# A change to a kernel

A Trainium2 kernel in Tile. Each change is traced through the code before it is run; then its result is given, and at the end why.

## The inputs

From the reference program:

~~~python
kernel_name = 'mk_decoder_preln_d1_seqx_r8_5eba38'
~~~

The reference program's inputs, by name, type and shape:

~~~text
x: float32 [2, 256, 512]
ctx_4096: float32 [2, 512, 512]
L0_attn_norm_w: float32 [512]
L0_attn_in_proj_w: float32 [18560, 512]
L0_attn_conv_w: float32 [10240, 4]
L0_attn_conv_b: float32 [10240]
L0_attn_dt_bias: float32 [128]
L0_attn_A_log: float32 [128]
L0_attn_Dp: float32 [128]
L0_attn_gnorm_w: float32 [8192]
L0_attn_out_proj_w: float32 [512, 8192]
L0_xattn_x1_scale: float32 [1]
L0_xattn_x1_zp: float32 [1]
L0_xattn_x2_scale: float32 [1]
L0_xattn_x2_zp: float32 [1]
L0_ffn_W: float32 [512, 512]
L0_ffn_b: float32 [512]
L0_ffn_A: float32 [512, 32]
L0_ffn_Bmat: float32 [32, 512]
L0_ffn_LiMEs: float32 [8, 32]
~~~

## The kernel

This version passes the check below. Parts that the changes do not touch are left out, as marked.

~~~python
from contextlib import ExitStack
import concourse.bass as bass
import concourse.tile as tile
from concourse import bass_isa, mybir
from concourse._compat import with_exitstack
F32 = mybir.dt.float32
AF = mybir.ActivationFunctionType
ALU = mybir.AluOpType
AX = mybir.AxisListType
PSUM = bass.MemoryType.PSUM
P = 128
NB = 2
NT = 4
T = NT * P
S = T // NB
D = 512
KD = D // P
NG = 8
GJ = 8
HD = 64
DI = NG * GJ * P
NE = 8
RANK = 32
NA = T // 2
NR = T + NB * P
WARMUP = 20
ROUND = 12582912.0
GATE0, HID0, B0, C0, DT0 = 0, 64, 128, 136, 144
def power(nc, pool, var, n, name):
    r0 = pool.tile([P, n], F32, tag="rs_r0", name=f"r0_{name}")
    ex = pool.tile([P, n], F32, tag="rs_ex", name=f"ex_{name}")
    nc.gpsimd.memset(ex[:], -0.5)
    nc.gpsimd.tensor_tensor(r0[:], var, ex[:], ALU.pow)
    return r0
def newton(nc, pool, out, r0, var, n, name):
    t0 = pool.tile([P, n], F32, tag="rs_t0", name=f"t0_{name}")
    nc.vector.tensor_tensor(t0[:], r0[:], r0[:], ALU.mult)
    nc.vector.tensor_tensor(t0[:], t0[:], var, ALU.mult)
    nc.vector.tensor_scalar(t0[:], t0[:], -0.5, 1.5, ALU.mult, ALU.add)
    nc.vector.tensor_tensor(out, r0[:], t0[:], ALU.mult)
# ... lines 41 to 66 left out
):
    nc = tc.nc
    manual = {mybir.EngineType.PE, mybir.EngineType.Pool, mybir.EngineType.DVE, mybir.EngineType.Activation}
    ctx.enter_context(tc.manual_schedule(engines=manual))
    const = ctx.enter_context(tc.tile_pool(name="const", bufs=1))
    wpool = ctx.enter_context(tc.tile_pool(name="weights", bufs=4))
    small = ctx.enter_context(tc.tile_pool(name="small", bufs=2))
    loaded = []
    def load_w(*rows, name):
        w = wpool.tile([P, 2, KD, P], F32, tag="w", name=name)
        if rows[1] == rows[0] + 1:
            ins = nc.sync.dma_start(out=w[:], in_=in_w[rows[0] : rows[0] + 2].rearrange("r p k o -> p r k o"))
        else:
            for n, r in enumerate(rows):
                ins = nc.sync.dma_start(out=w[:, n], in_=in_w[r])
        loaded.append(ins)
        return w
    acc = const.tile([P, NT, D], F32, name="acc")
# ... lines 85 to 87 left out
    ones = const.tile([P, P], F32, name="ones")
    ramp = const.tile([P, P], F32, name="ramp")
    ident = const.tile([P, P], F32, name="ident")
    nw = const.tile([P, KD], F32, name="nw")
    nc.sync.dma_start(out=nw[:], in_=norm_w)
    dtb = const.tile([P, 1], F32, name="dtb")
    alog = const.tile([P, 1], F32, name="alog")
    cw = const.tile([P, 80, 4], F32, name="cw")
    cb = const.tile([P, 80], F32, name="cb")
    gw = const.tile([P, NG * GJ], F32, name="gw")
    dsk = const.tile([P, NG * GJ], F32, name="dsk")
    sc = const.tile([P, 4], F32, name="sc")
    rsc = const.tile([P, 4], F32, name="rsc")
    hT = const.tile([P, KD, T], F32, name="hT")
    dt = const.tile([P, NT, P], F32, name="dt")
    dram = ctx.enter_context(tc.tile_pool(name="scratch", bufs=1, space=bass.MemoryType.DRAM))
    decays = dram.tile([P, NR], F32, name="decays")
    kvq = dram.tile([NB * 2, P, 2, D], F32, name="kvq")
    main = ctx.enter_context(ExitStack())
    ps_y = main.enter_context(tc.tile_pool(name="ps_y", bufs=1, space=PSUM))
    ps_misc = main.enter_context(tc.tile_pool(name="ps_misc", bufs=1, space=PSUM))
    ps_seed = main.enter_context(tc.tile_pool(name="ps_seed", bufs=1, space=PSUM))
    ps_out = main.enter_context(tc.tile_pool(name="ps_out", bufs=1, space=PSUM))
    pool = main.enter_context(tc.tile_pool(name="main", bufs=2))
    proj = ctx.enter_context(ExitStack())
    ps_proj = proj.enter_context(tc.tile_pool(name="ps_proj", bufs=2, space=PSUM))
    seed = ps_seed.tile([P, T], F32, tag="seed", name="seed")
    nc.vector.memset(ones[:], 1.0)
    nc.vector.tensor_tensor_scan(ramp[:], ones[:], ones[:], 0.0, ALU.mult, ALU.add)
    rowno = ps_misc.tile([P, P], F32, tag="misc", name="rowno")
    nc.tensor.matmul(rowno[:], ramp[0:1, :], ones[0:1, :], start=True, stop=True)
    nc.vector.tensor_tensor(ident[:], rowno[:], ramp[:], ALU.is_equal)
    warmup = ps_out.tile([P, P], F32, tag="po", name="warmup")
    for n in range(WARMUP):
        nc.tensor.matmul(warmup[:], ones[:], ones[:], start=True, stop=True)
    with ExitStack() as first:
        pro = first.enter_context(tc.tile_pool(name="pro", bufs=1))
        wdt = pool.tile([P, KD, P], F32, tag="conv", name="wdt")
        nc.sync.dma_start(out=wdt[:], in_=in_w[DT0])
        for to, of in ((dtb, dt_bias.rearrange("(h o) -> h o", o=1)), (alog, a_log.rearrange("(h o) -> h o", o=1))):
            nc.sync.dma_start(out=to[:], in_=of)
        mv = small.tile([P, NT, 2], F32, name="mv", bufs=1)
        for t in range(NT):
            st = pro.tile([P, 6], F32, tag="st", name=f"st_{t}", bufs=2)
            nc.vector.bn_stats(st[:], acc[:, t, :])
            nc.vector.bn_aggr(mv[:, t, :], st[:])
        both = pro.tile([P, NT], F32, name="both")
        nc.vector.tensor_scalar(both[:], mv[:, :, 1], 1.0 + 1e-5, 1e-10, ALU.mult, ALU.add)
        rboth = pro.tile([P, NT], F32, name="rboth")
        r0 = pro.tile([P, NT], F32, name="r0_both")
# ... lines 138 to 140 left out
        xh = [wpool.tile([P, 2, D], F32, tag="w", name=f"xh_{n}") for n in range(2)]
        pts = []
        for b in range(NB):
# ... lines 144 to 148 left out
            if b == 0:
                halves = [
                    ps.tile([P, 2, S], F32, tag=tag, name=f"pt_0_{tag}")[:]
                    for ps, tag in ((ps_misc, "misc"), (ps_y, "py"))
                ]
            else:
                halves = [
                    ps_proj.tile([P, 2, T], F32, tag="xy", name=f"pt_1_{h}")[:, 0, :].rearrange("p (k s) -> p k s", k=2)
# ... lines 157 to 164 left out
        pdt = ps_out.tile([P, T], F32, tag="po", name="pdt")
# ... lines 166 to 174 left out
        nega = pro.tile([P, 1], F32, name="nega")
        nc.scalar.activation(nega[:], alog[:], AF.Exp)
        nc.vector.tensor_scalar(nega[:], nega[:], -1.0, None, ALU.mult)
        soft0, soft1, soft2 = (
            wpool.tile([P, 4 * T], F32, tag="wo", name=f"soft_{n}", bufs=3) for n in range(3)
# ... lines 180 to 183 left out
        nc.scalar.activation(e, e, AF.Exp, scale=-1.0)
# ... lines 185 to 190 left out
        nc.scalar.activation(within, dth, AF.Exp, scale=nega[:])
        zeros = pro.tile([P, P], F32, name="zeros")
# ... lines 193 to 205 left out
    def dt_by_tokens():
        ptd = ps_y.tile([P, NT, P], F32, tag="py", name="ptd")
        for t in range(NT):
            nc.tensor.transpose(ptd[:, t, :], dth[:, t * P : (t + 1) * P], ident[:])
        nc.vector.tensor_copy(dt[:], ptd[:])
    res = {}
    def residual(n):
        if n == 0:
            res["var"] = small.tile([P, NT], F32, name="vare", bufs=1)
            nc.vector.tensor_scalar(res["var"][:], mv[:, :, 1], 1e-5, None, ALU.add)
            res["r0"] = power(nc, small, res["var"][:], NT, "l0")
        elif n == 1:
            res["rstd"] = small.tile([P, NT], F32, name="rstd_l0", bufs=1)
            newton(nc, small, res["rstd"][:], res["r0"], res["var"][:], NT, "l0")
        else:
            t = n - 2
            x1 = pool.tile([P, D], F32, tag="conv", name=f"x1_{t}")
            nc.vector.tensor_scalar(
                x1[:], acc[:, t, :], mv[:, t, 0:1], res["rstd"][:, t : t + 1], ALU.subtract, ALU.mult
            )
            nc.gpsimd.tensor_tensor(acc[:, t, :], acc[:, t, :], x1[:], ALU.add)
    def quantise(n):
        b, m = divmod(n, 2)
        w = wpool.tile([P, 2, D], F32, tag="w", name=f"kvin_{n}")
        nc.sync.dma_start(
            out=w[:], in_=ctx_kv[b, 2 * m * P : (2 * m + 2) * P].rearrange("(k p) n -> p k n", p=P)
        )
        yield
        nc.scalar.activation(w[:], w[:], AF.Relu, bias=sc[:, 3:4], scale=rsc[:, 2:3])
        yield
        nc.vector.tensor_scalar(w[:], w[:], 255.0, ROUND, ALU.min, ALU.add)
        nc.vector.tensor_scalar(w[:], w[:], ROUND, sc[:, 3:4], ALU.subtract, ALU.subtract)
        nc.sync.dma_start(out=kvq[n], in_=w[:])
        yield
# ... lines 240 to 243 left out
    hs = const.tile([P, 4, KD // 2, S], F32, name="hs")
    t1, t2, t3, t4 = (hs[:, n] for n in range(4))
    def sum_inputs():
        nc.gpsimd.tensor_tensor(t1, h00, h01, ALU.subtract)
        nc.gpsimd.tensor_tensor(t2, h11, t1, ALU.add)
        nc.gpsimd.tensor_tensor(t3, h11, h01, ALU.subtract)
        nc.gpsimd.tensor_tensor(t4, t2, h10, ALU.subtract)
    def project(pp, w):
        for k in range(KD):
            nc.tensor.matmul(pp, w[:, k, :], hT[:, k, :], start=(k == 0), stop=(k == KD - 1))
    def multiply(out, w, h):
        for k in range(KD // 2):
            nc.tensor.matmul(out, w[:, k, :], h[:, k, :], start=(k == 0), stop=(k == KD // 2 - 1))
    def by_batch(ap):
        return ap.rearrange("p (b s) -> p b s", b=NB)
    class Conv:
        def __init__(self, dst, pv, c, name):
            self.dst, self.pv, self.c = dst, pv, c
            self.a = pool.tile([P, T], F32, tag="conv", name=f"conv_{name}")
            nc.scalar.activation(
                by_batch(self.a[:]), pv, AF.Identity, bias=cb[:, c : c + 1], scale=cw[:, c, 3:4]
            )
        def taps(self):
            av, pv, c = by_batch(self.a[:]), self.pv, self.c
            for d in range(1, 4):
                nc.vector.scalar_tensor_tensor(
                    av[:, :, d:],
                    pv[:, :, : S - d],
                    cw[:, c, 3 - d : 4 - d],
                    av[:, :, d:],
                    ALU.mult,
                    ALU.add,
                )
        def finish(self):
            self.taps()
            nc.scalar.activation(self.dst, self.a[:], AF.Silu)
    class Tile:
        def __init__(self, c):
            self.c, self.plain = c, c <= GJ
            self.lT, self.mT = [], []
    def load_tile(c):
        z = Tile(c)
        z.w = wpool.tile([P, 2, KD, P], F32, tag="w", name=f"w_{c}")
        for n, r in enumerate((HID0 + c, GATE0 + c)):
            loaded.append(nc.sync.dma_start(out=z.w[:, n], in_=in_w[r]))
        z.dec = load_decays(c)
        return z
    def sum_weights(z):
        if not z.plain:
            a11, a12, a21, a22 = (z.w[:, r, h, :] for r in range(2) for h in (lo, hi))
            s = pool.tile([P, 3, KD // 2, P], F32, tag="ws", name=f"ws_{z.c}")
            s1, s2, s4 = (s[:, n] for n in range(3))
            s3 = a21
            nc.gpsimd.tensor_tensor(s1, a21, a22, ALU.add)
            nc.gpsimd.tensor_tensor(s2, s1, a11, ALU.add)
            nc.gpsimd.tensor_tensor(s3, a21, a11, ALU.add)
            nc.gpsimd.tensor_tensor(s4, s2, a12, ALU.add)
            z.a11, z.a12, z.a22, z.s1, z.s2, z.s3, z.s4 = a11, a12, a22, s1, s2, s3, s4
    def begin(z):
        z.xy = ps_proj.tile([P, 2, T], F32, tag="xy", name=f"xy_{z.c}")
        if z.plain:
            for n in range(2):
                project(z.xy[:, n, :], z.w[:, n])
            return
        z.halves = [z.xy[:, n, half] for n in range(2) for half in (slice(0, S), slice(S, T))]
        x0, x1, y0, y1 = z.halves
        multiply(x0, z.a11, h00)
        multiply(x1, z.s2, t2)
        multiply(y0, z.s1, t1)
        multiply(y1, z.s3, t3)
    def copy_first(z):
        if not z.plain:
            z.u = pool.tile([P, 2, S], F32, tag="u", name=f"u_{z.c}")
            nc.scalar.copy(z.u[:, 0], z.halves[0])
    def sum_begun(z):
        if not z.plain:
            z.v = pool.tile([P, 2, S], F32, tag="v", name=f"v_{z.c}", bufs=1)
            _, x1, _, y1 = z.halves
            u0, u1 = z.u[:, 0], z.u[:, 1]
            y = z.xy[:, 1, :].rearrange("p (n s) -> p n s", n=2)
            nc.vector.tensor_tensor(u1, x1, u0, ALU.subtract)
            nc.vector.tensor_tensor(z.v[:], y, z.u[:, 1:2].to_broadcast([P, 2, S]), ALU.subtract)
            nc.vector.tensor_tensor(u1, z.v[:, 0], y1, ALU.add)
    def complete(z):
        if not z.plain:
            _, x1, y0, y1 = z.halves
            multiply(x1, z.a12, h10)
            multiply(y0, z.s4, h11)
            multiply(y1, z.a22, t4)
    def sum_complete(z):
        if not z.plain:
            x1 = z.halves[1]
            y = z.xy[:, 1, :].rearrange("p (n s) -> p n s", n=2)
            nc.vector.tensor_tensor(x1, x1, z.u[:, 0], ALU.add)
            nc.vector.tensor_tensor(y, y, z.v[:], ALU.add)
    def start_conv(z):
        z.hid = pool.tile([P, T], F32, tag="hid", name=f"hid_{z.c}", bufs=2)
        flat = z.xy[:].rearrange("p n s -> p (n s)")
        z.conv = Conv(z.hid[:], by_batch(flat[:, 0:T] if z.plain else flat[:, S : S + T]), z.c, f"h_{z.c}")
    def gates(z, half):
        if half == 0:
            z.gate = pool.tile([P, T], F32, tag="gate", name=f"gate_{z.c}", bufs=2)
        cols = slice(half * S, (half + 1) * S)
        if not z.plain:
            nc.scalar.activation(z.gate[:, cols], (z.halves[3], z.u[:, 1])[half], AF.Silu, scale=-1.0)
        elif half == 0:
            nc.scalar.activation(z.gate[:], z.xy[:, 1, :], AF.Silu)
    def load_bc(g):
        return load_w(B0 + g, C0 + g, name=f"wbc_{g}")
    def project_state(g, n, wbc, pp):
        tag = ("bT", "cT")[n]
        project(pp, wbc[:, n])
        sT = pool.tile([P, T], F32, tag=tag, name=f"{tag}_{g}", bufs=1)
        return sT, Conv(sT[:], by_batch(pp), 64 + 8 * n + g, f"{tag}_{g}")
    def project_b(g, wbc):
        return project_state(g, 0, wbc, ps_out.tile([P, T], F32, tag="po", name=f"b_{g}")[:])
    def project_c(g, wbc):
        ps, tag = (ps_out, "po") if g == 1 else (ps_misc, "misc")
        return project_state(g, 1, wbc, ps.tile([P, T], F32, tag=tag, name=f"c_{g}")[:])
    def inside(g, bT, cT):
        pcb = ps_misc.tile([P, NT, P], F32, tag="misc", name=f"pcb_{g}")
        for t in range(NT):
            tok = slice(t * P, (t + 1) * P)
            nc.tensor.matmul(pcb[:, t, :], bT[:, tok], cT[:, tok], start=True, stop=True)
        inner = pool.tile([P, NT + NB, P], F32, tag="inner", name=f"inner_{g}")
        nc.scalar.copy(inner[:, 0:NT, :], pcb[:])
        return inner
    def between(g, bT, cT, inner, bank):
        ps, tag = bank
        pcr = ps.tile([P, NB, P], F32, tag=tag, name=f"pcr_{g}")
        for b in range(NB):
            tok0 = slice(b * S, b * S + P)
            tok1 = slice(b * S + P, (b + 1) * S)
            nc.tensor.matmul(pcr[:, b, :], bT[:, tok0], cT[:, tok1], start=True, stop=True)
        nc.scalar.copy(inner[:, NT : NT + NB, :], pcr[:])
    def load_decays(c):
        decs = []
        for n in range(2):
            dec = pool.tile([P, NR], F32, tag="dec", name=f"dec_{c}_{n}", bufs=5)
            loads.append(
                nc.sync.dma_start(out=dec[:], in_=decays[2 * c + n].partition_broadcast(P))
            )
            decs.append(dec)
        return decs
    def by_tokens(z):
        c = z.c
        pht = ps_misc.tile([P, NT, 2, HD], F32, tag="misc", name=f"pht_{c}")
        for t in range(NT):
            nc.tensor.transpose(
                pht[:, t].rearrange("p h d -> p (h d)"), z.hid[:, t * P : (t + 1) * P], ident[:]
            )
        z.hc = pool.tile([P, NT, 2, HD], F32, tag="hc", name=f"hc_{c}", bufs=2)
        nc.vector.tensor_tensor(
            z.hc[:],
            pht[:],
            dt[:, :, 2 * c : 2 * c + 2].unsqueeze(3).to_broadcast([P, NT, 2, HD]),
            ALU.mult,
        )
    def decayed(z, n):
        dec = z.dec[n]
        lT = pool.tile([P, NT + NB, P], F32, tag="lT", name=f"lT_{z.c}_{n}", bufs=4)
        nc.vector.tensor_tensor_scan(
            lT[:, 0:NT, :].rearrange("p t i -> p (t i)"), dec[:, 0:T], seed[:], 0.0, ALU.mult, ALU.add
        )
        for b in range(NB):
            nc.scalar.mul(lT[:, NT + b, :], dec[:, T + b * P : T + (b + 1) * P], lT[:, 2 * b, P - 1 : P])
        z.lT.append(lT)
    def weighted(z, n, inner):
        m = pool.tile([P, NT + NB, P], F32, tag="mT", name=f"mT_{z.c}_{n}", bufs=4)
        nc.gpsimd.tensor_tensor(m[:], z.lT[n][:], inner[:], ALU.mult)
        z.mT.append(m)
    def heads(z):
        z.py = ps_y.tile([P, T], F32, tag="py", name=f"py_{z.c}")
# ... lines 417 to 427 left out
    def gated(z, sqsum, yw):
        c, hid, gate, py = z.c, z.hid, z.gate, z.py
        y = pool.tile([P, T], F32, tag="y", name=f"y_{c}", bufs=1)
        nc.vector.scalar_tensor_tensor(
            py[:], hid[:], dsk[:, c : c + 1], py[:], ALU.mult, ALU.add
        )
        nc.vector.tensor_tensor(y[:], py[:], gate[:], ALU.mult)
        if c % GJ == 0:
            nc.scalar.activation(sqsum[:], y[:], AF.Square)
        else:
            sq = pool.tile([P, T], F32, tag="sq", name=f"sq_{c}", bufs=1)
            nc.scalar.activation(sq[:], y[:], AF.Square)
            nc.gpsimd.tensor_tensor(sqsum[:], sqsum[:], sq[:], ALU.add)
        nc.scalar.mul(yw, y[:], gw[:, c : c + 1])
    def norm(o):
        g = o.g
        pss = ps_misc.tile([P, NT], F32, tag="misc", name=f"pss_{g}")
        for t in range(NT):
            nc.tensor.matmul(
                pss[:, t : t + 1], o.sqsum[:, t * P : (t + 1) * P], ones[:, 0:1], start=True, stop=True
            )
        var = small.tile([P, NT], F32, tag="var", name=f"var_{g}")
        nc.vector.tensor_scalar(var[:], pss[:], 1.0 / (GJ * P), 1e-5, ALU.mult, ALU.add)
        def middle():
            o.r0 = power(nc, small, var[:], NT, f"g{g}")
        def end():
            o.rstd = small.tile([P, NT], F32, tag="rstd", name=f"rstd_{g}")
            newton(nc, small, o.rstd[:], o.r0, var[:], NT, f"g{g}")
        return middle, end
    class Out:
        def __init__(self, g):
            self.g, self.plain = g, g == NG - 1
            self.yw, self.wo, self.s1, self.t1, self.banks = [], [], [], [], []
    def new_yw(o):
        o.yw.append(pool.tile([P, 2, T], F32, tag="yw", name=f"yw_{o.g}_{len(o.yw)}", bufs=8))
    def left(o, r, h):
        return [w[:, h, r * S : (r + 1) * S] for w in o.yw]
    def right(o, h, n):
        cols = slice(n * (D // 2), (n + 1) * (D // 2))
        return [w[:, i, h, cols] for w in o.wo for i in range(2)]
    def load_wo(o):
        for m in range(2):
            w = wpool.tile([P, 2, 2, D], F32, tag="wo", name=f"wo_{o.g}_{m}", bufs=3)
            r0 = (o.g * GJ + 4 * m) * P
            nc.sync.dma_start(
                out=w[:], in_=out_w[r0 : r0 + 4 * P].rearrange("(i h p) o -> p i h o", p=P, h=2)
            )
            o.wo.append(w)
    def sum_s1s3(o, k):
        w = o.yw[k]
        s1 = pool.tile([P, S], F32, tag="s1", name=f"s1_{o.g}_{k}", bufs=5)
        nc.gpsimd.tensor_tensor(s1[:], w[:, 0, S:T], w[:, 1, S:T], ALU.add)
        nc.gpsimd.tensor_tensor(w[:, 0, S:T], w[:, 0, 0:S], w[:, 0, S:T], ALU.subtract)
        o.s1.append(s1[:])
    def sum_s2(o, k):
        w = o.yw[k]
        nc.gpsimd.tensor_tensor(w[:, 0, 0:S], o.s1[k], w[:, 0, 0:S], ALU.subtract)
    def sum_s4(o, k):
        w = o.yw[k]
        nc.gpsimd.tensor_tensor(w[:, 1, 0:S], w[:, 1, 0:S], w[:, 0, 0:S], ALU.subtract)
    def sum_t1(o, m):
        w = o.wo[m]
        t1 = pool.tile([P, 2, S], F32, tag="t1", name=f"t1_{o.g}_{m}")
        nc.gpsimd.tensor_tensor(t1[:], w[:, :, 0, S:D], w[:, :, 0, 0:S], ALU.subtract)
        o.t1.append(t1)
    def sum_t2(o, m):
        w = o.wo[m]
        nc.gpsimd.tensor_tensor(w[:, :, 0, 0:S], w[:, :, 1, S:D], o.t1[m][:], ALU.subtract)
    def sum_t3(o, m):
        w = o.wo[m]
        nc.gpsimd.tensor_tensor(w[:, :, 0, S:D], w[:, :, 1, S:D], w[:, :, 0, S:D], ALU.subtract)
    def sum_t4(o, m):
        w = o.wo[m]
        nc.gpsimd.tensor_tensor(w[:, :, 1, 0:S], w[:, :, 0, 0:S], w[:, :, 1, 0:S], ALU.subtract)
    usual_sums = {
        4 - GJ: [(sum_s1s3, 0)],
        6 - GJ: [(sum_s1s3, 1)],
        0: [(sum_s1s3, 2)],
        2: [(sum_s1s3, 3), (sum_t1, 0), (sum_t1, 1)],
        3: [(sum_s2, 0), (sum_s2, 1), (sum_s2, 2), (sum_s2, 3), (sum_t2, 0), (sum_t2, 1)],
        4: [(sum_t3, 0), (sum_t3, 1)],
# ... lines 509 to 511 left out
    turns_of_sums = [usual_sums] * (NG - 1)
    def block(o, lhs, rhs, name):
        o.po = ps_out.tile([P, 2, S], F32, tag="po", name=f"{name}_{o.g}")
        for t in range(2):
            for k in range(GJ // 2):
                nc.tensor.matmul(
                    o.po[:, t, :], lhs[k][:, t * P : (t + 1) * P], rhs[k], start=(k == 0), stop=(k == GJ // 2 - 1)
                )
    def add_block(o, r, n):
        cols = slice(n * (D // 2), (n + 1) * (D // 2))
        for t in range(2):
            tt = 2 * r + t
            nc.vector.scalar_tensor_tensor(
                acc[:, tt, cols], o.po[:, t, :], o.rstd[:, tt : tt + 1], acc[:, tt, cols], ALU.mult, ALU.add
            )
    def seventh(o, m):
        sub, add = ALU.subtract, ALU.add
        early = o.g == NG - 2
        if m == 0:
            block(o, left(o, 0, 0), right(o, 0, 0), "m1")
            o.u = pool.tile([P, 2, S], F32, tag="ou", name=f"ou_{o.g}", bufs=1)
            nc.scalar.copy(o.u[:], o.po[:])
        elif m == 1:
            block(o, left(o, 0, 1), right(o, 1, 0), "m2")
            middle, end = norm(o)
            nc.vector.tensor_tensor(o.po[:], o.po[:], o.u[:], add)
            middle()
            return lambda: (end(), add_block(o, 0, 0))
        elif m == 2:
            block(o, left(o, 0, 0), right(o, 0, 0), "m6")
            nc.vector.tensor_tensor(o.u[:], o.po[:], o.u[:], add)
            if early:
                nc.vector.tensor_tensor(o.u4[:], o.u4[:], o.u[:], add)
        elif m == 3:
            block(o, o.s1, [t[:, i] for t in o.t1 for i in range(2)], "m5")
            o.u4 = pool.tile([P, 2, S], F32, tag="ou4", name=f"ou4_{o.g}", bufs=1)
            if early:
                nc.scalar.copy(o.u4[:], o.po[:])
            else:
                nc.vector.tensor_tensor(o.u4[:], o.po[:], o.u[:], add)
        elif m == 4:
            block(o, left(o, 1, 0), right(o, 0, 1), "m7")
            nc.vector.tensor_tensor(o.u[:], o.po[:], o.u[:], add)
            nc.vector.tensor_tensor(o.po[:], o.po[:], o.u4[:], add)
            add_block(o, 1, 1)
        elif m == 5:
            block(o, left(o, 0, 1), right(o, 1, 1), "m3")
            nc.vector.tensor_tensor(o.po[:], o.po[:], o.u4[:], add)
            add_block(o, 0, 1)
        else:
            block(o, left(o, 1, 1), right(o, 1, 0), "m4")
            nc.vector.tensor_tensor(o.po[:], o.u[:], o.po[:], sub)
            add_block(o, 1, 0)
        return lambda: None
    def project_out(o, t, tiles):
        for j in tiles:
            nc.tensor.matmul(
                o.banks[t],
                o.yw[j // 2][:, j % 2, t * P : (t + 1) * P],
                o.wo[j // 4][:, j // 2 % 2, j % 2, :],
                start=(j == 0),
                stop=(j == GJ - 1),
            )
    def add_out(o, t):
        nc.vector.scalar_tensor_tensor(
            acc[:, t, :], o.banks[t], o.rstd[:, t : t + 1], acc[:, t, :], ALU.mult, ALU.add
        )
    last = main.enter_context(tc.tile_pool(name="last", bufs=1))
    fa = last.tile([P, KD, RANK], F32, name="fa")
    lim = last.tile([NE, RANK], F32, name="lim")
    limT = last.tile([RANK, NE], F32, name="limT")
    fb8 = last.tile([P, NE], F32, name="fb8")
    s12 = last.tile([P, 1], F32, name="s12")
    mzp = last.tile([P, 1], F32, name="mzp")
    mhalf = last.tile([P, 1], F32, name="mhalf")
    warm = last.tile([P, 1], F32, name="warm")
    kv, ends = [], {}
    def load_small():
        for n, to in enumerate((gw,)):
            nc.sync.dma_start(out=to[:], in_=gnorm_w)
        for half in range(2):
            nc.sync.dma_start(
                out=dsk[half * HD : (half + 1) * HD, :], in_=d_skip[half].partition_broadcast(HD)
            )
        for n, a in enumerate((x1_scale, x1_zp, x2_scale, x2_zp)):
            nc.sync.dma_start(out=sc[:, n : n + 1], in_=a.partition_broadcast(P))
        nc.sync.dma_start(out=fa[:], in_=ffn_a.rearrange("(k p) r -> p k r", p=P))
        nc.sync.dma_start(out=lim[:], in_=limes)
        nc.sync.dma_start(out=limT[:], in_=limes_t)
        nc.sync.dma_start(out=fb8[:], in_=ffn_b[0:NE].partition_broadcast(P))
    def scales():
        nc.vector.reciprocal(rsc[:, 0:1], sc[:, 0:1])
        nc.vector.reciprocal(rsc[:, 2:3], sc[:, 2:3])
        nc.vector.tensor_tensor(s12[:], sc[:, 0:1], sc[:, 2:3], ALU.mult)
        nc.gpsimd.memset(mhalf[:], -0.5)
    def load_last():
        fbm = pool.tile([P, D], F32, tag="cT", name="fbm", bufs=1)
        ends["fbm"] = fbm
        nc.sync.dma_start(out=fbm[0:RANK, :], in_=ffn_bm)
        nc.sync.dma_start(out=fbm[RANK : RANK + 1, :], in_=ffn_b.rearrange("(o d) -> o d", o=1))
        for n in range(2 * NB):
            w = wpool.tile([P, 2, D], F32, tag="w", name=f"kv_{n}")
            nc.sync.dma_start(out=w[:], in_=kvq[n])
            kv.append(w)
        ends["wf"] = wpool.tile([P, KD, D], F32, tag="wo", name="wf", bufs=3)
        nc.sync.dma_start(out=ends["wf"][:], in_=ffn_w.rearrange("(k p) o -> p k o", p=P))
    class Rows:
        def __init__(self, t):
            self.t, self.acc = t, acc[:, t, :]
        def stats(self, name):
            t = self.t
            st = small.tile([P, 6], F32, tag="t_st", name=f"st_{name}_{t}")
            nc.vector.bn_stats(st[:], self.acc)
            self.mv = small.tile([P, 2], F32, tag="t_mv", name=f"mv_{name}_{t}", bufs=4)
            nc.vector.bn_aggr(self.mv[:], st[:])
            self.var = small.tile([P, 1], F32, tag="t_var", name=f"var_{name}_{t}", bufs=4)
            nc.vector.tensor_scalar(self.var[:], self.mv[:, 1:2], 1e-5, None, ALU.add)
            self.r0 = small.tile([P, 1], F32, tag="t_r0", name=f"r0_{name}_{t}", bufs=4)
            nc.gpsimd.tensor_tensor(self.r0[:], self.var[:], mhalf[:], ALU.pow)
        def scaled(self, name, scale):
            t = self.t
            t0 = small.tile([P, 1], F32, tag="t_t0", name=f"t0_{name}_{t}")
            nc.vector.scalar_tensor_tensor(t0[:], self.r0[:], self.r0[:], self.var[:], ALU.mult, ALU.mult)
            nc.vector.tensor_scalar(t0[:], t0[:], -0.5, 1.5, ALU.mult, ALU.add)
            r = small.tile([P, 1], F32, tag="t_r", name=f"r_{name}_{t}")
            if scale is None:
                nc.vector.tensor_tensor(r[:], self.r0[:], t0[:], ALU.mult)
            else:
                nc.vector.scalar_tensor_tensor(r[:], self.r0[:], t0[:], scale, ALU.mult, ALU.mult)
            self.x = pool.tile([P, D], F32, tag="hid", name=f"x_{name}_{t}", bufs=2)
            nc.vector.tensor_scalar(self.x[:], self.acc, self.mv[:, 0:1], r[:], ALU.subtract, ALU.mult)
        def quantise(self):
            x = self.x
            nc.scalar.activation(x[:], x[:], AF.Relu, bias=sc[:, 1:2])
            nc.vector.tensor_scalar(x[:], x[:], 255.0, ROUND, ALU.min, ALU.add)
            nc.vector.tensor_scalar(x[:], x[:], ROUND, sc[:, 1:2], ALU.subtract, ALU.subtract)
        def transpose(self, name, tag, bufs):
            ps, bank = ((ps_misc, "misc"), (ps_y, "py"))[self.t % 2]
            self.pt = ps.tile([P, KD, P], F32, tag=bank, name=f"pt_{name}_{self.t}")
            for k in range(KD):
                nc.tensor.transpose(self.pt[:, k, :], self.x[:, k * P : (k + 1) * P], ident[:])
            self.xT = pool.tile([P, KD, P], F32, tag=tag, name=f"xT_{name}_{self.t}", bufs=bufs)
            nc.scalar.copy(self.xT[:], self.pt[:])
        def product(self, bank, of, stop=True, ks=range(KD)):
            for k in ks:
                nc.tensor.matmul(bank, self.xT[:, k, :], of(k), start=(k == 0), stop=(stop and k == KD - 1))
    rows = [Rows(t) for t in range(NT)]
    def bank(name):
        return ends["ps"].tile([P, T], F32, tag="bank", name=name)[:]
    def context(t):
        rows[t].pq = bank(f"pq_{t}")
        rows[t].product(rows[t].pq, lambda k: kv[2 * (t // 2) + k // 2][:, k % 2, :])
    def add_context(t):
        nc.vector.scalar_tensor_tensor(acc[:, t, :], rows[t].pq, s12[:], acc[:, t, :], ALU.mult, ALU.add)
    sel = last.tile([P, 2, NB, NE], F32, name="sel")
    def odd(ap):
        return ap.rearrange("p (a two) -> p a two", two=2)[:, :, 1]
    def begin_select():
        ends["pa"] = ps_seed.tile([P, 2, NB, NE], F32, tag="seed", name="pa")
        ends["zT"] = pool.tile([P, T], F32, tag="sqsum", name="zT", bufs=1)
        ends["zp"] = pool.tile([P, T], F32, tag="bT", name="zp", bufs=1)
        nc.gpsimd.memset(ends["zp"][RANK : RANK + 1, :], 1.0)
    def select(t):
        xT, pa, zT, wf = rows[t].xT, ends["pa"], ends["zT"], ends["wf"]
        pz = ps_out.tile([RANK, P], F32, tag="po", name=f"pz_{t}")
# ... lines 677 to 681 left out
        part = slice(half * HD, (half + 1) * HD)
# ... lines 683 to 686 left out
    def select_delta(t):
        b, half = divmod(t, 2)
        part = slice(half * HD, (half + 1) * HD)
        tok = slice(t * P, (t + 1) * P)
        nc.tensor.matmul(
            ends["pa"][part, 1, b, :], odd(ends["zT"][0:RANK, tok]), limT[:], start=True, stop=True
        )
    def feed_forward(t, ks=range(KD)):
        if ks[0] == 0:
            rows[t].pf = bank(f"pf_{t}")
        rows[t].product(rows[t].pf, lambda k: ends["wf"][:, k, :], stop=False, ks=ks)
    def weights_of_experts():
# ... lines 699 to 703 left out
        mx = last.tile([P, 2], F32, name="mx")
        nc.vector.tensor_reduce(mx[:], sel[:], AX.XY, ALU.max, apply_absolute_value=True)
        mall = last.tile([P, 2], F32, name="mall")
# ... lines 707 to 709 left out
        lo = last.tile([P, NB, NE], F32, name="lo")
        nc.vector.tensor_scalar(lo[:], sel[:, 0], mall[:, 0:1], None, ALU.mult)
        nc.vector.scalar_tensor_tensor(lo[:], sel[:, 1], mall[:, 1:2], lo[:], ALU.mult, ALU.add)
        def each(ap):
            return ap.unsqueeze(2).to_broadcast([P, NB, NE])
        red = last.tile([P, NB], F32, name="red")
# ... lines 716 to 721 left out
        top = last.tile([P, NB, NE], F32, name="top")
        for b in range(NB):
            nc.vector.max(top[:, b, :], lo[:, b, :])
        mk = last.tile([P, NB, NE], F32, name="mk")
# ... lines 726 to 735 left out
    def experts(lo):
        zT, zp, fbm = (ends[n] for n in ("zT", "zp", "fbm"))
        pwT = ps_misc.tile([NE, NA], F32, tag="misc", name="pwT")
# ... lines 739 to 741 left out
        wT = last.tile([NE, NA], F32, name="wT")
        nc.vector.tensor_copy(wT[:], pwT[:])
        pmx = ps_y.tile([RANK, NA], F32, tag="py", name="pmx")
# ... lines 745 to 757 left out
        for t in range(NT):
            pf = rows[t].pf
            out_t = pool.tile([P, D], F32, tag="lT", name=f"out_{t}", bufs=4)
            nc.vector.tensor_tensor(out_t[:], acc[:, t, :], pf, ALU.add)
            nc.sync.dma_start(out=out[t * P : (t + 1) * P, :], in_=out_t[:])
    outs = [Out(g) for g in range(NG)]
    ends_of = []
    def finish(z):
        g, j = divmod(z.c, GJ)
        o = outs[g]
        heads(z)
        if j == 0:
            o.sqsum = pool.tile([P, T], F32, tag="sqsum", name=f"sqsum_{g}", bufs=1)
        if j % 2 == 0:
            new_yw(o)
        gated(z, o.sqsum, o.yw[-1][:, j % 2, :])
    usual = {1: 0, 2: 1, 4: 2, 5: 3, 6: 4, 7: 5, 8: 6}
    turns = [usual] * (NG - 2) + [{1: 0, 2: 1, 3: 3, 4: 2, 5: 4, 6: 5, 7: 6}]
    inner = {}
    NTILE = NG * GJ
    last_o = outs[NG - 1]
    sum_inputs()
    tiles = [load_tile(0)]
    wbc = load_bc(0)
    nc.sync.dma_start(out=cw[:], in_=conv_w)
    nc.sync.dma_start(out=cb[:], in_=conv_b)
    load_small()
    states, convs = {}, {}
    for c in range(NTILE + 2):
        g, j = divmod(c, GJ)
        z = tiles[c] if c < NTILE else None
        z1 = tiles[c - 1] if 1 <= c <= NTILE else None
        z2 = tiles[c - 2] if c >= 2 else None
        if z:
            begin(z)
        if c + 1 < NTILE:
            tiles.append(load_tile(c + 1))
            sum_weights(tiles[c + 1])
        if z1:
            sum_complete(z1)
        while ends_of:
            ends_of.pop()()
        q, part = divmod(c - 7, GJ)
        if 0 <= q < 2 * NB and part <= 2:
            if part == 0:
                part_of_context = quantise(q)
            next(part_of_context)
        if z1:
            start_conv(z1)
            gates(z1, 0)
        if z:
            copy_first(z)
        if c > 1 and z1:
            decayed(z1, 0)
            weighted(z1, 0, inner[z1.c // GJ])
        if c == 1:
            convs.pop(1).finish()
        if z1:
            gates(z1, 1)
            z1.conv.finish()
        if z:
            sum_begun(z)
        if 1 in convs:
            convs.pop(1).finish()
        for o, turn in ((outs[g] if z else None, j - GJ), (outs[g - 1], j)):
            if o and 0 <= o.g <= g and not o.plain:
                for stage, n in turns_of_sums[o.g].get(turn, ()):
                    stage(o, n)
        if c > 1 and z1:
            decayed(z1, 1)
            weighted(z1, 1, inner[z1.c // GJ])
        if c == 1:
            inner[0] = inside(0, states[0], states[1])
            between(0, states[0], states[1], inner[0], (ps_y, "py"))
            nc.vector.tensor_copy(seed[:].rearrange("p (t i) -> p t i", t=NT), ident[:].unsqueeze(1).to_broadcast([P, NT, P]))
            for n in range(2):
                decayed(z1, n)
            for n in range(2):
                weighted(z1, n, inner[0])
        if z and j == 6 and g + 1 < NG:
            inner[g + 1] = inside(g + 1, states[0], states[1])
        if z and j == 7 and g + 1 < NG:
            between(g + 1, states[0], states[1], inner[g + 1], (ps_misc, "misc"))
        if c == NTILE or (0 < g < NG and j == 1):
            with tc.issue_after(loads[7].ins):
                load_wo(outs[g - 1])
        for o, turn in ((outs[g - 1], j), (outs[g - 2], j + GJ)):
            if 0 <= o.g < g and not o.plain and turn in turns[o.g]:
                ends_of.append(seventh(o, turns[o.g][turn]))
        if c >= NTILE:
            if c == NTILE:
                proj.close()
                ends["ps"] = main.enter_context(tc.tile_pool(name="ps_tail", bufs=4, space=PSUM))
            if c == NTILE:
                last_o.banks.append(ps_out.tile([P, T], F32, tag="po", name="po_0")[:])
                project_out(last_o, 0, range(6))
            else:
                last_o.banks += [bank(f"po_{t}") for t in range(1, NT)]
                project_out(last_o, 1, range(6))
                project_out(last_o, 2, range(2))
        if c == 0:
            states[0], conv_b = project_b(0, wbc)
            dt_by_tokens()
        if z2:
            finish(z2)
        if z and j == 3 and g + 1 < NG:
            states[0], conv_b = project_b(g + 1, wbc)
        if z1:
            by_tokens(z1)
        if c == 0 or (z and j == 3 and g + 1 < NG):
            conv_b.finish()
        if z:
            complete(z)
        if 2 <= c < GJ:
            residual(c - 2)
        if c == 1:
            scales()
        if z and j == 1 and g + 1 < NG:
            wbc = load_bc(g + 1)
        if c == NTILE - 1:
            load_last()
        if c == 0 or c == 4 or (z and j == 3 and 0 < g < NG - 1):
            states[1], convs[1] = project_c(g + 1 if c else 0, wbc)
    project_out(last_o, 0, range(6, 7))
    project_out(last_o, 2, range(2, 6))
    middle, end = norm(last_o)
    middle()
# ... lines 885 to 946 left out
def kernel(**inputs):
# ... lines 948 to 982 left out
    for name, v in operands:
        v = np.ascontiguousarray(v)
        arrays[f"in_{name}"] = v
        args.append(
            nc.dram_tensor(f"in_{name}", v.shape, mybir.dt.from_np(v.dtype), kind="ExternalInput").ap()
        )
    args.append(nc.dram_tensor("out_0", (T, D), F32, kind="ExternalOutput").ap())
# ... lines 990 to 994 left out
~~~

## The check

Each version is built for the chip and then run in the instruction-level simulator with its race detector on. The run must end, and the outputs must be finite and agree with the reference within bounds. A version can fail by a data race, a semaphore race, a deadlock, NaN or inf, wrong values, a read of memory that it has not written, or a refusal by the build. The simulator fills memory that was never written with NaN and refuses most reads of bytes that still belong to an earlier tile. Tile gives a tile its slot at its first write; tiles of one tag take their slots in the order in which the code first writes them, while other ready work may be reordered; a deadlock over slots is found when the kernel is built. The race detector takes semaphore waits and drains, with what follows from them, as order. Queue order serves between TensorE's matmuls and transposes, except in the row-tile case below; on another engine it does not order a compute instruction's write after an earlier compute instruction's read, whatever the distance. It also counts as data races, when nothing orders them, two engines on one PSUM bank and 32-partition quadrant, reads included; two matmuls from different row tiles of one tiling mode into one bank and quadrant; and two Pool instructions in which different Q7 cores both read or both write the same 16 partitions, the cores being counted from each operand's start partition. A wait on an engine's compute instruction covers its earlier compute instructions. Most reads of SBUF or PSUM bytes last written under another tensor's name are refused, padding included.

## Change 1, to the kernel above

~~~diff
--- before.py
+++ after.py
@@ -71,16 +71,6 @@
     const = ctx.enter_context(tc.tile_pool(name="const", bufs=1))
     wpool = ctx.enter_context(tc.tile_pool(name="weights", bufs=4))
     small = ctx.enter_context(tc.tile_pool(name="small", bufs=2))
-    loaded = []
-    def load_w(*rows, name):
-        w = wpool.tile([P, 2, KD, P], F32, tag="w", name=name)
-        if rows[1] == rows[0] + 1:
-            ins = nc.sync.dma_start(out=w[:], in_=in_w[rows[0] : rows[0] + 2].rearrange("r p k o -> p r k o"))
-        else:
-            for n, r in enumerate(rows):
-                ins = nc.sync.dma_start(out=w[:, n], in_=in_w[r])
-        loaded.append(ins)
-        return w
     acc = const.tile([P, NT, D], F32, name="acc")
     nc.scalar.preload_act_table_set("natural_log_exp_and_others")
     for t in range(NT):
@@ -94,6 +84,7 @@
     alog = const.tile([P, 1], F32, name="alog")
     cw = const.tile([P, 80, 4], F32, name="cw")
     cb = const.tile([P, 80], F32, name="cb")
+    ncw = const.tile([P, NG, 4], F32, name="ncw")
     gw = const.tile([P, NG * GJ], F32, name="gw")
     dsk = const.tile([P, NG * GJ], F32, name="dsk")
     sc = const.tile([P, 4], F32, name="sc")
@@ -257,41 +248,39 @@
     def by_batch(ap):
         return ap.rearrange("p (b s) -> p b s", b=NB)
     class Conv:
-        def __init__(self, dst, pv, c, name):
-            self.dst, self.pv, self.c = dst, pv, c
+        def __init__(self, dst, pvs, w, c, name):
+            self.dst, self.w = dst, w
             self.a = pool.tile([P, T], F32, tag="conv", name=f"conv_{name}")
-            nc.scalar.activation(
-                by_batch(self.a[:]), pv, AF.Identity, bias=cb[:, c : c + 1], scale=cw[:, c, 3:4]
-            )
-        def taps(self):
-            av, pv, c = by_batch(self.a[:]), self.pv, self.c
+            av, n = by_batch(self.a[:]), NB // len(pvs)
+            self.parts = [(av[:, i * n : (i + 1) * n], pv) for i, pv in enumerate(pvs)]
+            for a, pv in self.parts:
+                nc.scalar.activation(a, pv, AF.Identity, bias=cb[:, c : c + 1], scale=w[:, 3:4])
+        def finish(self):
             for d in range(1, 4):
-                nc.vector.scalar_tensor_tensor(
-                    av[:, :, d:],
-                    pv[:, :, : S - d],
-                    cw[:, c, 3 - d : 4 - d],
-                    av[:, :, d:],
-                    ALU.mult,
-                    ALU.add,
-                )
-        def finish(self):
-            self.taps()
+                for a, pv in self.parts:
+                    nc.vector.scalar_tensor_tensor(
+                        a[:, :, d:], pv[:, :, : S - d], self.w[:, 3 - d : 4 - d], a[:, :, d:], ALU.mult, ALU.add
+                    )
             nc.scalar.activation(self.dst, self.a[:], AF.Silu)
     class Tile:
         def __init__(self, c):
-            self.c, self.plain = c, c <= GJ
+            self.c, self.name, self.plain = c, f"{c}", c <= GJ
+            self.rows = HID0 + c, GATE0 + c
             self.lT, self.mT = [], []
-    def load_tile(c):
-        z = Tile(c)
-        z.w = wpool.tile([P, 2, KD, P], F32, tag="w", name=f"w_{c}")
-        for n, r in enumerate((HID0 + c, GATE0 + c)):
-            loaded.append(nc.sync.dma_start(out=z.w[:, n], in_=in_w[r]))
-        z.dec = load_decays(c)
-        return z
+    class State:
+        def __init__(self, g):
+            self.g, self.name, self.plain = g, f"bc_{g}", g <= 1
+            self.rows = B0 + g, C0 + g
+    def load(z):
+        z.w = wpool.tile([P, 2, KD, P], F32, tag="w", name=f"w_{z.name}")
+        for n, r in enumerate(z.rows):
+            nc.sync.dma_start(out=z.w[:, n], in_=in_w[r])
+        if isinstance(z, Tile):
+            z.dec = load_decays(z.c)
     def sum_weights(z):
         if not z.plain:
             a11, a12, a21, a22 = (z.w[:, r, h, :] for r in range(2) for h in (lo, hi))
-            s = pool.tile([P, 3, KD // 2, P], F32, tag="ws", name=f"ws_{z.c}")
+            s = pool.tile([P, 3, KD // 2, P], F32, tag="ws", name=f"ws_{z.name}")
             s1, s2, s4 = (s[:, n] for n in range(3))
             s3 = a21
             nc.gpsimd.tensor_tensor(s1, a21, a22, ALU.add)
@@ -300,7 +289,7 @@
             nc.gpsimd.tensor_tensor(s4, s2, a12, ALU.add)
             z.a11, z.a12, z.a22, z.s1, z.s2, z.s3, z.s4 = a11, a12, a22, s1, s2, s3, s4
     def begin(z):
-        z.xy = ps_proj.tile([P, 2, T], F32, tag="xy", name=f"xy_{z.c}")
+        z.xy = ps_proj.tile([P, 2, T], F32, tag="xy", name=f"xy_{z.name}")
         if z.plain:
             for n in range(2):
                 project(z.xy[:, n, :], z.w[:, n])
@@ -313,11 +302,11 @@
         multiply(y1, z.s3, t3)
     def copy_first(z):
         if not z.plain:
-            z.u = pool.tile([P, 2, S], F32, tag="u", name=f"u_{z.c}")
+            z.u = pool.tile([P, 2, S], F32, tag="u", name=f"u_{z.name}")
             nc.scalar.copy(z.u[:, 0], z.halves[0])
     def sum_begun(z):
         if not z.plain:
-            z.v = pool.tile([P, 2, S], F32, tag="v", name=f"v_{z.c}", bufs=1)
+            z.v = pool.tile([P, 2, S], F32, tag="v", name=f"v_{z.name}", bufs=1)
             _, x1, _, y1 = z.halves
             u0, u1 = z.u[:, 0], z.u[:, 1]
             y = z.xy[:, 1, :].rearrange("p (n s) -> p n s", n=2)
@@ -336,10 +325,21 @@
             y = z.xy[:, 1, :].rearrange("p (n s) -> p n s", n=2)
             nc.vector.tensor_tensor(x1, x1, z.u[:, 0], ALU.add)
             nc.vector.tensor_tensor(y, y, z.v[:], ALU.add)
+    def hid_of(z):
+        return by_batch(z.xy[:].rearrange("p n s -> p (n s)")[:, 0:T] if z.plain else z.xy[:].rearrange("p n s -> p (n s)")[:, S : S + T])
     def start_conv(z):
-        z.hid = pool.tile([P, T], F32, tag="hid", name=f"hid_{z.c}", bufs=2)
-        flat = z.xy[:].rearrange("p n s -> p (n s)")
-        z.conv = Conv(z.hid[:], by_batch(flat[:, 0:T] if z.plain else flat[:, S : S + T]), z.c, f"h_{z.c}")
+        if isinstance(z, Tile):
+            z.hid = pool.tile([P, T], F32, tag="hid", name=f"hid_{z.c}", bufs=2)
+            z.convs = [Conv(z.hid[:], [hid_of(z)], cw[:, z.c], z.c, f"h_{z.c}")]
+            return
+        g = z.g
+        z.sT = [pool.tile([P, T], F32, tag=f"{n}T", name=f"{n}T_{g}", bufs=1) for n in "bc"]
+        z.convs = [Conv(z.sT[0][:], [hid_of(z)], cw[:, 64 + g], 64 + g, f"b_{g}")]
+        if z.plain:
+            pvs, w = [by_batch(z.xy[:, 1, :])], cw[:, 72 + g]
+        else:
+            pvs, w = [a.unsqueeze(1) for a in (z.halves[3], z.u[:, 1])], ncw[:, g]
+        z.convs.append(Conv(z.sT[1][:], pvs, w, 72 + g, f"c_{g}"))
     def gates(z, half):
         if half == 0:
             z.gate = pool.tile([P, T], F32, tag="gate", name=f"gate_{z.c}", bufs=2)
@@ -348,18 +348,6 @@
             nc.scalar.activation(z.gate[:, cols], (z.halves[3], z.u[:, 1])[half], AF.Silu, scale=-1.0)
         elif half == 0:
             nc.scalar.activation(z.gate[:], z.xy[:, 1, :], AF.Silu)
-    def load_bc(g):
-        return load_w(B0 + g, C0 + g, name=f"wbc_{g}")
-    def project_state(g, n, wbc, pp):
-        tag = ("bT", "cT")[n]
-        project(pp, wbc[:, n])
-        sT = pool.tile([P, T], F32, tag=tag, name=f"{tag}_{g}", bufs=1)
-        return sT, Conv(sT[:], by_batch(pp), 64 + 8 * n + g, f"{tag}_{g}")
-    def project_b(g, wbc):
-        return project_state(g, 0, wbc, ps_out.tile([P, T], F32, tag="po", name=f"b_{g}")[:])
-    def project_c(g, wbc):
-        ps, tag = (ps_out, "po") if g == 1 else (ps_misc, "misc")
-        return project_state(g, 1, wbc, ps.tile([P, T], F32, tag=tag, name=f"c_{g}")[:])
     def inside(g, bT, cT):
         pcb = ps_misc.tile([P, NT, P], F32, tag="misc", name=f"pcb_{g}")
         for t in range(NT):
@@ -500,8 +488,8 @@
         w = o.wo[m]
         nc.gpsimd.tensor_tensor(w[:, :, 1, 0:S], w[:, :, 0, 0:S], w[:, :, 1, 0:S], ALU.subtract)
     usual_sums = {
-        4 - GJ: [(sum_s1s3, 0)],
-        6 - GJ: [(sum_s1s3, 1)],
+        -4: [(sum_s1s3, 0)],
+        -2: [(sum_s1s3, 1)],
         0: [(sum_s1s3, 2)],
         2: [(sum_s1s3, 3), (sum_t1, 0), (sum_t1, 1)],
         3: [(sum_s2, 0), (sum_s2, 1), (sum_s2, 2), (sum_s2, 3), (sum_t2, 0), (sum_t2, 1)],
@@ -509,7 +497,8 @@
         5: [(sum_s4, 0), (sum_s4, 1), (sum_s4, 2), (sum_s4, 3)],
         6: [(sum_t4, 0), (sum_t4, 1)],
     }
-    turns_of_sums = [usual_sums] * (NG - 1)
+    last_sums = {n + (n >= 4): of for n, of in usual_sums.items()}
+    turns_of_sums = [usual_sums] * (NG - 2) + [last_sums]
     def block(o, lhs, rhs, name):
         o.po = ps_out.tile([P, 2, S], F32, tag="po", name=f"{name}_{o.g}")
         for t in range(2):
@@ -600,6 +589,7 @@
         nc.sync.dma_start(out=limT[:], in_=limes_t)
         nc.sync.dma_start(out=fb8[:], in_=ffn_b[0:NE].partition_broadcast(P))
     def scales():
+        nc.vector.tensor_scalar(ncw[:], cw[:, 72:80], -1.0, None, ALU.mult)
         nc.vector.reciprocal(rsc[:, 0:1], sc[:, 0:1])
         nc.vector.reciprocal(rsc[:, 2:3], sc[:, 2:3])
         nc.vector.tensor_tensor(s12[:], sc[:, 0:1], sc[:, 2:3], ALU.mult)
@@ -771,113 +761,118 @@
         if j % 2 == 0:
             new_yw(o)
         gated(z, o.sqsum, o.yw[-1][:, j % 2, :])
+    GT = GJ + 1
+    BC = GJ // 2
+    order = []
+    for g in range(NG):
+        for q in range(GT):
+            if q != BC:
+                order.append((g, q, Tile(g * GJ + q - (q > BC))))
+            elif g + 1 < NG:
+                order.append((g, q, State(g + 1)))
+    order += [(NG, q, None) for q in range(2)]
     usual = {1: 0, 2: 1, 4: 2, 5: 3, 6: 4, 7: 5, 8: 6}
-    turns = [usual] * (NG - 2) + [{1: 0, 2: 1, 3: 3, 4: 2, 5: 4, 6: 5, 7: 6}]
+    turns = [usual] * (NG - 2) + [{1: 0, 2: 1, 3: 3, 5: 2, 6: 4, 7: 5, 8: 6}]
     inner = {}
-    NTILE = NG * GJ
     last_o = outs[NG - 1]
     sum_inputs()
-    tiles = [load_tile(0)]
-    wbc = load_bc(0)
+    load(order[0][2])
+    state = State(0)
+    load(state)
     nc.sync.dma_start(out=cw[:], in_=conv_w)
     nc.sync.dma_start(out=cb[:], in_=conv_b)
     load_small()
-    states, convs = {}, {}
-    for c in range(NTILE + 2):
-        g, j = divmod(c, GJ)
-        z = tiles[c] if c < NTILE else None
-        z1 = tiles[c - 1] if 1 <= c <= NTILE else None
-        z2 = tiles[c - 2] if c >= 2 else None
+    for s, (g, q, z) in enumerate(order):
+        z1, z2 = (order[s - n][2] if s >= n else None for n in (1, 2))
+        tile1 = isinstance(z1, Tile)
+        c = g * GJ + q - (q > BC) if q != BC or g == NG else None
         if z:
             begin(z)
-        if c + 1 < NTILE:
-            tiles.append(load_tile(c + 1))
-            sum_weights(tiles[c + 1])
+        if order[min(s + 1, len(order) - 1)][2]:
+            load(order[s + 1][2])
+            sum_weights(order[s + 1][2])
         if z1:
             sum_complete(z1)
         while ends_of:
             ends_of.pop()()
-        q, part = divmod(c - 7, GJ)
-        if 0 <= q < 2 * NB and part <= 2:
+        n, part = divmod(s - GJ, GT)
+        if 0 <= n < 2 * NB and part <= 2:
             if part == 0:
-                part_of_context = quantise(q)
+                part_of_context = quantise(n)
             next(part_of_context)
         if z1:
             start_conv(z1)
+        if tile1:
             gates(z1, 0)
         if z:
             copy_first(z)
-        if c > 1 and z1:
+        if tile1 and s > 1:
             decayed(z1, 0)
             weighted(z1, 0, inner[z1.c // GJ])
-        if c == 1:
-            convs.pop(1).finish()
+        if s == 1:
+            for conv in state.convs:
+                conv.finish()
         if z1:
-            gates(z1, 1)
-            z1.conv.finish()
+            if tile1:
+                gates(z1, 1)
+            for conv in z1.convs:
+                conv.finish()
+            if not tile1:
+                state = z1
         if z:
             sum_begun(z)
-        if 1 in convs:
-            convs.pop(1).finish()
-        for o, turn in ((outs[g] if z else None, j - GJ), (outs[g - 1], j)):
+        for o, turn in ((outs[g] if g < NG else None, q - GT), (outs[g - 1], q)):
             if o and 0 <= o.g <= g and not o.plain:
                 for stage, n in turns_of_sums[o.g].get(turn, ()):
                     stage(o, n)
-        if c > 1 and z1:
+        if tile1 and s > 1:
             decayed(z1, 1)
             weighted(z1, 1, inner[z1.c // GJ])
-        if c == 1:
-            inner[0] = inside(0, states[0], states[1])
-            between(0, states[0], states[1], inner[0], (ps_y, "py"))
-            nc.vector.tensor_copy(seed[:].rearrange("p (t i) -> p t i", t=NT), ident[:].unsqueeze(1).to_broadcast([P, NT, P]))
+        if s == 1:
+            inner[0] = inside(0, *state.sT)
+            between(0, *state.sT, inner[0], (ps_y, "py"))
+            nc.vector.tensor_copy(
+                seed[:].rearrange("p (t i) -> p t i", t=NT), ident[:].unsqueeze(1).to_broadcast([P, NT, P])
+            )
             for n in range(2):
                 decayed(z1, n)
             for n in range(2):
                 weighted(z1, n, inner[0])
-        if z and j == 6 and g + 1 < NG:
-            inner[g + 1] = inside(g + 1, states[0], states[1])
-        if z and j == 7 and g + 1 < NG:
-            between(g + 1, states[0], states[1], inner[g + 1], (ps_misc, "misc"))
-        if c == NTILE or (0 < g < NG and j == 1):
+        if q == GT - 2 and g + 1 < NG:
+            inner[g + 1] = inside(g + 1, *state.sT)
+        if q == GT - 1 and g + 1 < NG:
+            between(g + 1, *state.sT, inner[g + 1], (ps_misc, "misc"))
+        if g == NG and q == 0 or 0 < g < NG and q == 1:
             with tc.issue_after(loads[7].ins):
                 load_wo(outs[g - 1])
-        for o, turn in ((outs[g - 1], j), (outs[g - 2], j + GJ)):
-            if 0 <= o.g < g and not o.plain and turn in turns[o.g]:
-                ends_of.append(seventh(o, turns[o.g][turn]))
-        if c >= NTILE:
-            if c == NTILE:
-                proj.close()
-                ends["ps"] = main.enter_context(tc.tile_pool(name="ps_tail", bufs=4, space=PSUM))
-            if c == NTILE:
-                last_o.banks.append(ps_out.tile([P, T], F32, tag="po", name="po_0")[:])
-                project_out(last_o, 0, range(6))
-            else:
-                last_o.banks += [bank(f"po_{t}") for t in range(1, NT)]
-                project_out(last_o, 1, range(6))
-                project_out(last_o, 2, range(2))
-        if c == 0:
-            states[0], conv_b = project_b(0, wbc)
+        o = outs[g - 1]
+        if 0 <= o.g < g and not o.plain and q in turns[o.g]:
+            ends_of.append(seventh(o, turns[o.g][q]))
+        if g == NG and q == 0:
+            proj.close()
+            ends["ps"] = main.enter_context(tc.tile_pool(name="ps_tail", bufs=4, space=PSUM))
+            last_o.banks.append(ps_out.tile([P, T], F32, tag="po", name="po_0")[:])
+            project_out(last_o, 0, range(6))
+        elif g == NG:
+            last_o.banks += [bank(f"po_{t}") for t in range(1, NT)]
+            project_out(last_o, 1, range(6))
+            project_out(last_o, 2, range(2))
+        if s == 0:
+            begin(state)
             dt_by_tokens()
-        if z2:
+            start_conv(state)
+        if isinstance(z2, Tile):
             finish(z2)
-        if z and j == 3 and g + 1 < NG:
-            states[0], conv_b = project_b(g + 1, wbc)
-        if z1:
+        if tile1:
             by_tokens(z1)
-        if c == 0 or (z and j == 3 and g + 1 < NG):
-            conv_b.finish()
         if z:
             complete(z)
-        if 2 <= c < GJ:
-            residual(c - 2)
-        if c == 1:
+        if 2 <= s < 2 + 2 + NT:
+            residual(s - 2)
+        if s == 1:
             scales()
-        if z and j == 1 and g + 1 < NG:
-            wbc = load_bc(g + 1)
-        if c == NTILE - 1:
+        if isinstance(z, Tile) and z.c == NG * GJ - 1:
             load_last()
-        if c == 0 or c == 4 or (z and j == 3 and 0 < g < NG - 1):
-            states[1], convs[1] = project_c(g + 1 if c else 0, wbc)
     project_out(last_o, 0, range(6, 7))
     project_out(last_o, 2, range(2, 6))
     middle, end = norm(last_o)
~~~

### Trace

1. The diff, hunk by hunk.
- `load_w` and `loaded` go; the B/C weights then load through `load`, tag "w" (4 slots).
- `ncw` [P, NG, 4] is added to `const`.
- `Conv` takes a list of views `pvs` and a weight view `w`; `taps` merges into `finish`. Tag "conv" is unchanged.
- `State(g)` is added beside `Tile`; `load` replaces `load_tile`; "ws", "xy", "u" and "v" names use `z.name`.
- `start_conv` handles a `State` with two `Conv` objects; tags "bT" and "cT" have one slot each.
- `project_b`, `project_c` and `load_bc` go, and with them their use of "po" and "misc".
- Sums and turns are rekeyed to groups of nine steps, with `last_sums` for group 6.
- `scales` writes `ncw`.
- The main loop runs over `order`.

2. `order`: GT=9, BC=4. Group 0 is tiles 0..3, State(1), tiles 4..7. Group 7 has no q=4, since `elif g + 1 < NG` is false. Two `None` entries follow. Total 7*9+8+2 = 73, so s runs 0..72. At s=72 `order[min(s + 1, 72)][2]` is None, and at s=70 the entry 71 is None, so nothing is loaded past the end. This indexing holds.

3. Are the yw halves ready for the sums? A tile at step s is finished at s+2. In group 1, q=3 (j=3) finishes at q=5. Key -4 is q=5: `sum_s1s3` on yw[0], whose tiles j=0,1 finished at q=2 and q=3. Key -2 is q=7: yw[1], finished by q=5. Key 0: yw[2], tiles at q=5 and 6, finished at q=7 and 8. Key 2: yw[3], tiles at q=7 and 8, finished at the next q=0 and 1. Each precedes its sum.

4. Is the seven-product order kept for group 6? `last_sums` has keys -4,-2,0,2,3,5,6,7. Turns are 1:m1, 2:m2, 3:m5, 5:m6, 6:m7, 7:m3, 8:m4. At q=3 s2 and t2 are made, and m5 reads `o.s1` and `o.t1` only. At q=5 m6 reads s2 and t2; t3 is emitted before it but writes only columns S:D. At q=6 m7 reads s3 and t3. At q=7 m3 reads s4 from q=6. At q=8 m4 reads t4 from q=7. `u4` is written at q=3, before m6 adds to it. The missing q=4 is skipped by both tables.

5. Is C's sign right for a non-plain State? `gates` applies `scale=-1.0` to `z.halves[3]` and `z.u[:, 1]`, so both hold negated values. `ncw` multiplies them by -1 times the weights, while the bias stays `cb`. `ncw` comes from `cw[:, 72:80]`, shape [P,8,4], on VectorE in `scales` at s=1. The first non-plain State is State(2), much later, so the bytes are written under that name before use.

6. PSUM: "xy" has two slots of two banks. At s=0, `begin(z)` takes xy_0 and `begin(state)` takes xy_bc_0. At s=1 `begin` of tile 1 needs xy_0 or xy_bc_0 released. The readers of xy_0 are `start_conv(z1)`, `gates` and the taps, on ScalarE and VectorE. Does any need a later TensorE instruction? Tile 1 is plain, so `copy_first` and `sum_begun` are empty; none of those reads itself needs xy_1. By itself, this wait closes, provided ScalarE and VectorE reach the reads.

7. ScalarE's way to those reads uses tag "conv". `pool` is `tc.tile_pool(name="main", bufs=2)`, and `self.a = pool.tile([P, T], F32, tag="conv", ...)` gives no `bufs`, so there are two slots. First writes in code order: wdt, then at s=0 `start_conv(state)` makes `z.convs` with conv_b_0 and conv_c_0. Each constructor writes its tile by `nc.scalar.activation(a, pv, AF.Identity, ...)`. With wdt finished, both slots now hold conv_b_0 and conv_c_0.

8. When does either leave? The last reader is `nc.scalar.activation(self.dst, self.a[:], AF.Silu)` in `finish`. At s=0 no `finish` of state's convs is called. At s=1 the text is `if z1: start_conv(z1)`, then `gates(z1, 0)`, and only afterwards `if s == 1: for conv in state.convs: conv.finish()`. So `start_conv(z1)` first-writes conv_h_0, a third live "conv" tile, before either Silu.

9. Can the Silu go ahead of that write? Both are ScalarE instructions, and `manual` contains `mybir.EngineType.Activation`, passed to `tc.manual_schedule`, which keeps that engine in written order. The Trainium skill's PSUM page calls the ScalarE queue strict FIFO. Conv_h_0's Identity therefore waits for a slot whose release needs a Silu behind it in the same queue. The VectorE taps on conv_b_0 may run, but they do not release it.

10. Did the earlier code have three live too? There `conv_b.finish()` ran in c=0 before `project_c` made conv_cT_0, so at c=1 only conv_cT_0 and conv_h_0 were live when `convs.pop(1).finish()` ran. Two slots were enough. In the new code the pair is retained across the step.

11. Later trips: at s=5, z1 is State(1); its two convs are made after tile 3's conv finished at s=4, and both finish in s=5 before `residual(3)` writes its x1 in the same tag. For a middle group the pair likewise starts and finishes in one step. The excess is only at s=1.

12. Remaining places. "w" order is xh_0, xh_1, w_0, w_bc_0, w_1; there is room for four, and the xh tiles are last read in the prologue. `residual` keeps s=2..7. "bT" and "cT" of group g+1 are rewritten at q=5, after group g's `between` one group earlier. The SBUF growth is 128 bytes per partition for `ncw`. `experts`, `heads`, `kernel`, `select` and `weights_of_experts` are partly left out, and nothing here rests on them.

13. Weighing: the sums, turns, signs and xy slots close. The cycle on tag "conv" is the one fault found: conv_h_0 needs a slot held by conv_b_0 or conv_c_0, whose Silu stands behind it on ScalarE. It is independent of data and timing. The forecast is a deadlock found during the build; the remaining doubt is whether the manual schedule lets ScalarE take the Silu first.

Verdict before the run: it deadlocks (chance of passing: 5 in 100).

### Result

The version deadlocked.

~~~text
DeadlockException: Deadlock detected!
Tile dec_2_1_323 (needed by I-324, InstDMACopy from kernel.py::372) is waiting for a slot of tag 'dec' of pool 'main' (bufs=5); all of that tag's slots are held by dec_0_0_252, dec_0_1_254, dec_1_0_284, dec_1_1_286, dec_2_0_321.
Tile conv_h_0_326 (needed by I-327, InstActivation from kernel.py::257) is waiting for a slot of tag 'conv' of pool 'main' (bufs=2); all of that tag's slots are held by conv_b_0_305, conv_c_0_307.
Tile w_5_579 (needed by I-580, InstDMACopy from kernel.py::277) is waiting for a slot of tag 'w' of pool 'weights' (bufs=4); all of that tag's slots are held by w_2_318, w_3_387, w_4_515, w_bc_1_453.
If the tiles on a line above must be live at the same time, raise bufs= for their tag or give some of them another tag.
  line 985, in kernel: with tile.TileContext(nc) as tc:
~~~

## Trying a fix

Steps 7 to 9 found this fault: on the message's second line `conv_h_0_326` needs one of the two "conv" slots held by `conv_b_0_305` and `conv_c_0_307`, whose Silus stand behind it on ScalarE. The "dec" and "w" lines name tiles waiting on work behind that stall.

~~~diff
--- before.py
+++ after.py
@@ -810,7 +810,4 @@
             decayed(z1, 0)
             weighted(z1, 0, inner[z1.c // GJ])
-        if s == 1:
-            for conv in state.convs:
-                conv.finish()
         if z1:
             if tile1:
@@ -862,4 +859,6 @@
             dt_by_tokens()
             start_conv(state)
+            for conv in state.convs:
+                conv.finish()
         if isinstance(z2, Tile):
             finish(z2)
~~~

Both Silus of State(0) now precede conv_h_0's Identity, so its slot is freed by earlier work; the taps need only xy_bc_0, cw and the Identities. No tile or byte is added, and bT and cT are new at s=0. Later pairs finish within their own step. The xy, u, v, ws, s1 and yw counts close on a recount. The risk is a value or race fault hidden by the deadlock, or one in left-out lines. Chance of passing: 86 in 100.

The patched version passed the check.

The run confirms that the patched version builds and passes; it was not run on a chip. The patch cures the fault: both Silus stand ahead of conv_h_0's Identity on ScalarE. It gives up only the later placement of State(0)'s taps and Silus, after tile 0's Identity and gate, and keeps the rest of the change. Another place to mend is the tag itself: a third "conv" slot, for 2,048 more bytes per partition; this was not run, and the printed lines do not show whether SBUF has room for it. The line that names `conv_h_0_326` is the second of the message's waits, not its second line.

## Why change 1 failed

The deciding rule is that a tile gets its slot at its first write, while a manually scheduled engine keeps its written order. The slot part is stated with the check, and the order comes from `tc.manual_schedule`. In the first kernel, `conv_b.finish()` ran in c=0 before `project_c`, so only conv_cT_0 and conv_h_0 were live together at c=1.

On a chip. The build stops while the instructions are being ordered, so no program exists and nothing reaches a chip.

The trace in hindsight. The forecast was right, and by the real cause. Steps 7 to 9 decided it, and they hold. The result settles step 13's doubt whether ScalarE could take the Silu first: it could not. The 'dec' and 'w' waits in the message were not forecast. The closings of steps 3 to 6 get no support from the failed build, but the patched version keeps those lines and passes. No deciding step rested on left-out lines.

To carry over. When a change merges two short-lived tiles of one tag into a pair kept across a loop step, list the first writes and last reads of that tag in the written order of the manually scheduled engine, the first trips included. Compare the most tiles live at once with `bufs`. Where there are more, it is a deadlock if every last read that could free a slot stands behind the new tile's first write in that order, or depends on that write.
